# Attention block: score PSUM tiles regrouped into three single-bank buffers each for scores and transposed scores, with semaphore counts per half-slot

A Trainium2 kernel in raw Bass, reviewed for correctness before it was run.

## The reference

~~~python
import numpy as np
import jax
import jax.numpy as jnp
def _softmax(x, axis=-1):
    return jax.nn.softmax(x, axis=axis)
def _gelu(x):
    return jax.nn.gelu(x, approximate=True)
def _silu(x):
    return jax.nn.silu(x)
def _sigmoid(x):
    return jax.nn.sigmoid(x)
def _layernorm(x, axis=-1, eps=1e-05):
    m = jnp.mean(x, axis=axis, keepdims=True)
    v = jnp.var(x, axis=axis, keepdims=True)
    return (x - m) / jnp.sqrt(v + eps)
def _scatter_add(tgt, idx, src, axis=0):
    return tgt.at[idx].add(src)
def _segment_sum(src, seg, n):
    return jax.ops.segment_sum(src, seg, n)
kernel_name = 'mk_xattn_ffn_d2_seqx_r4_dc2b4e'
def setup_inputs(seed: int=0):
    np.random.seed(seed)
    _w = jnp.asarray
    def _rec_inputs():
        import jax
        import jax.numpy as jnp
        _rk = jax.random.key(seed)
        x = -0.0002928 + 1 * jax.random.normal(jax.random.fold_in(_rk, 1), (8, 256, 256), jnp.float32)
        _lenS = 256 - jax.random.randint(jax.random.fold_in(_rk, 7), (8,), 0, max(1, 256 // 4) + 1, jnp.int32)
        _lenS2 = 256 - jax.random.randint(jax.random.fold_in(_rk, 8), (8,), 0, max(1, 256 // 4) + 1, jnp.int32)
        _ctx_1024P = jax.random.normal(jax.random.fold_in(_rk, 11), (8, 16, 256), jnp.float32)
        _ctx_1024c = jax.random.dirichlet(jax.random.fold_in(_rk, 511), 0.3 * jnp.ones((16,), jnp.float32), (8, 256))
        _ctx_1024t = jnp.einsum('bsk,bkd->bsd', _ctx_1024c, _ctx_1024P)
        _ctx_1024t = _ctx_1024t * jax.lax.rsqrt(jnp.mean(jnp.square(_ctx_1024t)) + 1e-12) * 0.953939
        ctx_1024 = -1.39393e-06 + 0.999914 * (_ctx_1024t + 0.3 * jax.random.normal(jax.random.fold_in(_rk, 611), (8, 256, 256), jnp.float32))
        return (x, ctx_1024)
    x, ctx_1024 = _rec_inputs()
    def _L0_xattn_setup():
        import jax, jax.numpy as jnp
        import numpy as np
        D_MODEL = 256
        HEADS = 16
        HEAD_DIM = D_MODEL // HEADS
        key = jax.random.key(seed)
        ks = jax.random.split(key, 11)
        B, S = (2, 512)
        scale = 1.0 / np.sqrt(D_MODEL)
        inp = {'q': jax.random.normal(ks[0], (B, S, D_MODEL), jnp.float32), 'k': jax.random.normal(ks[1], (B, S, D_MODEL), jnp.float32), 'v': jax.random.normal(ks[2], (B, S, D_MODEL), jnp.float32), 'Wq': jax.random.normal(ks[3], (D_MODEL, D_MODEL), jnp.float32) * scale, 'bq': jax.random.normal(ks[4], (D_MODEL,), jnp.float32) * scale, 'Wk': jax.random.normal(ks[5], (D_MODEL, D_MODEL), jnp.float32) * scale, 'bk': jax.random.normal(ks[6], (D_MODEL,), jnp.float32) * scale, 'Wv': jax.random.normal(ks[7], (D_MODEL, D_MODEL), jnp.float32) * scale, 'bv': jax.random.normal(ks[8], (D_MODEL,), jnp.float32) * scale, 'Wo': jax.random.normal(ks[9], (D_MODEL, D_MODEL), jnp.float32) * scale, 'bo': jax.random.normal(ks[10], (D_MODEL,), jnp.float32) * scale}
        return inp
    _L0_xattn_all = _L0_xattn_setup()
    _L0_xattn_in = {k: v for k, v in _L0_xattn_all.items() if k in ('Wq', 'bq', 'Wk', 'bk', 'Wv', 'bv', 'Wo', 'bo')}
    del _L0_xattn_all
    def _L0_ffn_setup():
        import jax, jax.numpy as jnp
        import numpy as np
        E = 8
        H = 256
        I = 256
        TOPK = 2
        key = jax.random.key(seed)
        k1, k2, k3, k4 = jax.random.split(key, 4)
        hidden_states = jax.random.normal(k1, (2, 256, H), dtype=jnp.float32)
        router_weight = jax.random.normal(k2, (E, H), dtype=jnp.float32) * 0.02
        w1 = jax.random.normal(k3, (E, 2 * I, H), dtype=jnp.float32) * 0.02
        w2 = jax.random.normal(k4, (E, H, I), dtype=jnp.float32) * 0.02
        return {'hidden_states': hidden_states, 'router_weight': router_weight, 'w1': w1, 'w2': w2}
    _L0_ffn_all = _L0_ffn_setup()
    _L0_ffn_in = {k: v for k, v in _L0_ffn_all.items() if k in ('router_weight', 'w1', 'w2')}
    del _L0_ffn_all
    def _L1_xattn_setup():
        import jax, jax.numpy as jnp
        import numpy as np
        B, SQ, SK, HID, NH = (4, 512, 512, 256, 16)
        HD = HID // NH
        def _heads(x):
            b, s, _ = x.shape
            return x.reshape(b, s, NH, HD).transpose(0, 2, 1, 3)
        key = jax.random.key(seed)
        ks = jax.random.split(key, 8)
        s = 1.0 / np.sqrt(HID)
        return {'hidden_states': jax.random.normal(ks[0], (B, SQ, HID), jnp.float32), 'context': jax.random.normal(ks[1], (B, SK, HID), jnp.float32), 'Wq': jax.random.normal(ks[2], (HID, HID), jnp.float32) * s, 'bq': jnp.zeros((HID,), jnp.float32), 'Wk': jax.random.normal(ks[3], (HID, HID), jnp.float32) * s, 'bk': jnp.zeros((HID,), jnp.float32), 'Wv': jax.random.normal(ks[4], (HID, HID), jnp.float32) * s, 'bv': jnp.zeros((HID,), jnp.float32)}
    _L1_xattn_all = _L1_xattn_setup()
    _L1_xattn_in = {k: v for k, v in _L1_xattn_all.items() if k in ('Wq', 'bq', 'Wk', 'bk', 'Wv', 'bv')}
    del _L1_xattn_all
    def _L1_ffn_setup():
        import jax, jax.numpy as jnp
        import numpy as np
        B, S, H, E, I, MAX_K, A_HID = (2, 512, 256, 8, 672, 6, 50)
        key = jax.random.key(seed)
        ks = jax.random.split(key, 10)
        sc = 0.02
        return {'hidden_states': jax.random.normal(ks[0], (B, S, H), dtype=jnp.float32), 'router_w': jax.random.normal(ks[1], (E, H), dtype=jnp.float32) * sc, 'actor_w1': jax.random.normal(ks[2], (A_HID, H), dtype=jnp.float32) * sc, 'actor_b1': jnp.zeros((A_HID,), dtype=jnp.float32), 'actor_w2': jax.random.normal(ks[3], (MAX_K, A_HID), dtype=jnp.float32) * sc, 'actor_b2': jnp.zeros((MAX_K,), dtype=jnp.float32), 'gate_w': jax.random.normal(ks[4], (E, I, H), dtype=jnp.float32) * sc, 'up_w': jax.random.normal(ks[5], (E, I, H), dtype=jnp.float32) * sc, 'down_w': jax.random.normal(ks[6], (E, H, I), dtype=jnp.float32) * sc}
    _L1_ffn_all = _L1_ffn_setup()
    _L1_ffn_in = {k: v for k, v in _L1_ffn_all.items() if k in ('router_w', 'actor_w1', 'actor_b1', 'actor_w2', 'actor_b2', 'gate_w', 'up_w', 'down_w')}
    del _L1_ffn_all
    return {'x': x, 'ctx_1024': ctx_1024, 'L0_xattn_Wq': _L0_xattn_in['Wq'], 'L0_xattn_bq': _L0_xattn_in['bq'], 'L0_xattn_Wk': _L0_xattn_in['Wk'], 'L0_xattn_bk': _L0_xattn_in['bk'], 'L0_xattn_Wv': _L0_xattn_in['Wv'], 'L0_xattn_bv': _L0_xattn_in['bv'], 'L0_xattn_Wo': _L0_xattn_in['Wo'], 'L0_xattn_bo': _L0_xattn_in['bo'], 'L0_ffn_router_weight': _L0_ffn_in['router_weight'], 'L0_ffn_w1': _L0_ffn_in['w1'], 'L0_ffn_w2': _L0_ffn_in['w2'], 'L1_xattn_Wq': _L1_xattn_in['Wq'], 'L1_xattn_bq': _L1_xattn_in['bq'], 'L1_xattn_Wk': _L1_xattn_in['Wk'], 'L1_xattn_bk': _L1_xattn_in['bk'], 'L1_xattn_Wv': _L1_xattn_in['Wv'], 'L1_xattn_bv': _L1_xattn_in['bv'], 'L1_ffn_router_w': _L1_ffn_in['router_w'], 'L1_ffn_actor_w1': _L1_ffn_in['actor_w1'], 'L1_ffn_actor_b1': _L1_ffn_in['actor_b1'], 'L1_ffn_actor_w2': _L1_ffn_in['actor_w2'], 'L1_ffn_actor_b2': _L1_ffn_in['actor_b2'], 'L1_ffn_gate_w': _L1_ffn_in['gate_w'], 'L1_ffn_up_w': _L1_ffn_in['up_w'], 'L1_ffn_down_w': _L1_ffn_in['down_w']}
def reference(x, ctx_1024, L0_xattn_Wq, L0_xattn_bq, L0_xattn_Wk, L0_xattn_bk, L0_xattn_Wv, L0_xattn_bv, L0_xattn_Wo, L0_xattn_bo, L0_ffn_router_weight, L0_ffn_w1, L0_ffn_w2, L1_xattn_Wq, L1_xattn_bq, L1_xattn_Wk, L1_xattn_bk, L1_xattn_Wv, L1_xattn_bv, L1_ffn_router_w, L1_ffn_actor_w1, L1_ffn_actor_b1, L1_ffn_actor_w2, L1_ffn_actor_b2, L1_ffn_gate_w, L1_ffn_up_w, L1_ffn_down_w):
    import jax
    import jax.numpy as jnp
    def _L0_xattn_ref(q, k, v, Wq, bq, Wk, bk, Wv, bv, Wo, bo):
        import jax, jax.numpy as jnp
        import numpy as np
        D_MODEL = 256
        HEADS = 16
        HEAD_DIM = D_MODEL // HEADS
        B, S, _ = q.shape
        inv_sqrt_d = 1.0 / np.sqrt(HEAD_DIM).astype(np.float32)
        def split_heads(x):
            return x.reshape(B, S, HEADS, HEAD_DIM).transpose(0, 2, 1, 3)
        qw = split_heads(q @ Wq + bq)
        kw = split_heads(k @ Wk + bk)
        vw = split_heads(v @ Wv + bv)
        scores = jnp.einsum('bhqd,bhkd->bhqk', qw, kw) * inv_sqrt_d
        weights = jax.nn.softmax(scores, axis=-1)
        ctx = jnp.einsum('bhqk,bhkd->bhqd', weights, vw)
        ctx = ctx.transpose(0, 2, 1, 3).reshape(B, S, D_MODEL)
        return ctx @ Wo + bo
    def _L0_ffn_ref(hidden_states, router_weight, w1, w2):
        import jax, jax.numpy as jnp
        import numpy as np
        E = 8
        H = 256
        I = 256
        TOPK = 2
        orig_shape = hidden_states.shape
        h = hidden_states.reshape(-1, H)
        T = h.shape[0]
        logits = h @ router_weight.T
        top_logits, top_idx = jax.lax.top_k(logits, TOPK)
        scores = jax.nn.softmax(top_logits.astype(jnp.float32), axis=-1)
        combine = jnp.zeros((T, E), dtype=jnp.float32)
        combine = combine.at[jnp.arange(T)[:, None], top_idx].add(scores)
        out = jnp.zeros((T, H), dtype=h.dtype)
        for e in range(E):
            gu = h @ w1[e].T
            gate, up = (gu[:, :I], gu[:, I:])
            inter = jax.nn.silu(gate) * up
            out = out + combine[:, e:e + 1] * (inter @ w2[e].T)
        return out.reshape(orig_shape)
    def _L1_xattn_ref(hidden_states, context, Wq, bq, Wk, bk, Wv, bv):
        import jax, jax.numpy as jnp
        import numpy as np
        B, SQ, SK, HID, NH = (4, 512, 512, 256, 16)
        HD = HID // NH
        def _heads(x):
            b, s, _ = x.shape
            return x.reshape(b, s, NH, HD).transpose(0, 2, 1, 3)
        q = _heads(hidden_states @ Wq + bq)
        k = _heads(context @ Wk + bk)
        v = _heads(context @ Wv + bv)
        scores = jnp.einsum('bhqd,bhkd->bhqk', q, k) / jnp.sqrt(jnp.float32(HD))
        probs = jax.nn.softmax(scores, axis=-1)
        ctx = jnp.einsum('bhqk,bhkd->bhqd', probs, v)
        return ctx.transpose(0, 2, 1, 3).reshape(hidden_states.shape[0], -1, NH * HD)
    def _L1_ffn_ref(hidden_states, router_w, actor_w1, actor_b1, actor_w2, actor_b2, gate_w, up_w, down_w):
        import jax, jax.numpy as jnp
        import numpy as np
        B, S, H, E, I, MAX_K, A_HID = (2, 512, 256, 8, 672, 6, 50)
        probs = jax.nn.softmax(jnp.einsum('bsh,eh->bse', hidden_states, router_w).astype(jnp.float32), axis=-1)
        a_h = jax.nn.gelu(jnp.einsum('bsh,ah->bsa', hidden_states, actor_w1) + actor_b1)
        actor_logits = jnp.clip(jnp.einsum('bsa,ka->bsk', a_h, actor_w2) + actor_b2, -30.0, 30.0)
        sampled_k = jnp.argmax(actor_logits, axis=-1) + 1
        order = jnp.argsort(-probs, axis=-1)
        rank = jnp.argsort(order, axis=-1)
        mask = rank < sampled_k[..., None]
        scores = jnp.where(mask, probs, 0.0).astype(hidden_states.dtype)
        out = jnp.zeros_like(hidden_states)
        for e in range(E):
            g = jnp.einsum('bsh,ih->bsi', hidden_states, gate_w[e])
            u = jnp.einsum('bsh,ih->bsi', hidden_states, up_w[e])
            y = jnp.einsum('bsi,hi->bsh', jax.nn.silu(g) * u, down_w[e])
            out = out + scores[..., e:e + 1] * y
        return out
    x = x + _L0_xattn_ref(_layernorm(x, axis=-1), ctx_1024, ctx_1024, L0_xattn_Wq, L0_xattn_bq, L0_xattn_Wk, L0_xattn_bk, L0_xattn_Wv, L0_xattn_bv, L0_xattn_Wo, L0_xattn_bo)
    x = x + _L0_ffn_ref(_layernorm(x, axis=-1), L0_ffn_router_weight, L0_ffn_w1, L0_ffn_w2)
    x = x + _L1_xattn_ref(_layernorm(x, axis=-1), ctx_1024, L1_xattn_Wq, L1_xattn_bq, L1_xattn_Wk, L1_xattn_bk, L1_xattn_Wv, L1_xattn_bv)
    x = x + _L1_ffn_ref(_layernorm(x, axis=-1), L1_ffn_router_w, L1_ffn_actor_w1, L1_ffn_actor_b1, L1_ffn_actor_w2, L1_ffn_actor_b2, L1_ffn_gate_w, L1_ffn_up_w, L1_ffn_down_w)
    return x
_drawn_inputs = setup_inputs
def setup_inputs(seed=0):
    import zlib
    import numpy as np
    out = dict(_drawn_inputs(seed))
    spreads = {'L1_xattn_bq': (0.0, 0.474),
     'L1_xattn_bk': (0.0, 0.8),
     'L1_xattn_bv': (0.0, 0.1),
     'L1_ffn_actor_b1': (0.0, 0.1),
     'L1_ffn_actor_b2': (0.0, 0.8)}
    factors = {'L0_xattn_bq': 5.271,
     'L0_xattn_bk': 8.0,
     'L0_ffn_router_weight': 6.666,
     'L0_ffn_w1': 5.807,
     'L0_ffn_w2': 5.821,
     'L1_ffn_router_w': 8.0,
     'L1_ffn_gate_w': 8.0,
     'L1_ffn_up_w': 8.0,
     'L1_ffn_down_w': 8.0}
    for name, (base, spread) in spreads.items():
        noise = np.random.default_rng([zlib.crc32(name.encode()), seed]).standard_normal(out[name].shape)
        drawn = base * np.exp(spread * noise) if base else spread * noise
        out[name] = jnp.asarray(drawn.astype(out[name].dtype))
    for name, factor in factors.items():
        out[name] = (out[name] * factor).astype(out[name].dtype)
    return out
~~~

## The kernel before

This version passed the check below.

Parts that the change does not touch are left out, as marked.

~~~python
import concourse.bass as bass
from concourse import mybir
from contextlib import ExitStack
F32 = mybir.dt.float32
F32R = mybir.dt.float32r
BF16 = mybir.dt.bfloat16
I32 = mybir.dt.int32
ALU = mybir.AluOpType
ACT = mybir.ActivationFunctionType
AXX = mybir.AxisListType.X
P = 128
B, S, D = 8, 256, 256
T = B * S
NT = T // P
TB = S // P
FC = D // P
NH, HD = 16, 16
NP = NH // 2
KR = 3 * HD
VW = 32
EPS = 1e-5
SCORE_SCALE = 0.25
GROUPS = 4
STEPS = 7
NBUF = 4
DIRECT = 2
LEAD = 12
class Mem:
    held = []
    def __init__(self, nc, tag):
        self.nc, self.tag, self.stack = nc, tag, ExitStack()
    def __enter__(self):
        return self
    def __exit__(self, *a):
        self.stack.close()
    def sb(self, name, shape, dt=F32):
        return self.stack.enter_context(self.nc.sbuf_tensor(f"{self.tag}_{name}", shape, dt))
    def ps(self, name, shape, dt=F32):
        return self.stack.enter_context(self.nc.psum_tensor(f"{self.tag}_{name}", shape, dt))
    def sem(self, name):
        Mem.held.append(self.nc.alloc_semaphore(f"{self.tag}_{name}"))
        return Mem.held[-1]
    @staticmethod
    def release(nc):
        nc.clear_and_free_semaphores(Mem.held)
        Mem.held = []
        nc.all_engine_barrier()
    def sems(self, name, n=2):
        return [self.sem(f"{name}{i}") for i in range(n)]
class Chain:
    def __init__(self, eng, sem):
        self.eng, self.sem, self.n = eng, sem, 0
    def step(self, ins):
        self.n += 1
        ins.then_inc(self.sem, 1)
    def wait(self):
        self.eng.wait_ge(self.sem, self.n)
def loop(eng, n, body):
    body(0)
    with eng.Fori(1, n) as i:
        body(i)
def wait(eng, sem, value):
    if not (isinstance(value, int) and value <= 0):
        eng.wait_ge(sem, value)
class Norm:
    def __init__(self, m):
        self.st = m.sb("st", [P, NT, 6])
        self.mv = m.sb("mv", [P, NT, 2])
        self.ve = m.sb("ve", [P, NT])
        self.root_sb = m.sb("root", [P, NT])
        self.y = m.sb("y", [P, NT])
        self.z = m.sb("z", [P, NT])
# ... lines 73 to 99 left out
    def normalise(self, act, out, x_sb, tile, g):
        act.wait_ge(self.steps, STEPS * (g + 1))
        return act.activation(out, x_sb[:, tile, :], ACT.Identity, bias=self.shift[:, tile:tile + 1],
                              scale=self.rstd[:, tile:tile + 1])
    def root(self, act, g):
        tiles = slice(NT // GROUPS * g, NT // GROUPS * (g + 1))
# ... lines 106 to 112 left out
class Operands:
    def __init__(self, m, parts):
        self.parts = parts
        self.qs = [m.sb(f"qs{n}", [P, NP, S], F32R) for n in range(NBUF)]
        self.ks = [m.sb(f"ks{n}", [P, NP, S], F32R) for n in range(NBUF)]
        self.q_in, self.k_in = m.sems("q_in", NBUF), m.sems("k_in", NBUF)
    def kinds(self, n):
        return (self.qs, (0, 0, 1)) if n == 0 else (self.ks, (0, 1, 0))
    def stack(self, sp, n, b, part, j, src, done):
        bufs, kinds = self.kinds(n)
        for r, kind in enumerate(kinds):
            if kind == part:
                row = 64 * j + HD * r
                sp.dma_start(bufs[b % NBUF][row:row + HD, :, :].bitcast(F32), src).then_inc(done, 16)
    def load(self, sp, b):
        for n, done in enumerate((self.q_in, self.k_in)):
            for j in range(2):
                for part in range(2):
                    src = self.parts[2 * n + part][b, j].rearrange("(d p) s -> d p s", p=NP)
                    self.stack(sp, n, b, part, j, src, done[b % NBUF])
    def load_ones(self, sp, ones, done):
        for n in range(NBUF):
            for j in range(2):
                row = 64 * j + KR
                sp.dma_start(self.ks[n][row:row + 1, :, :].bitcast(F32), ones[:]).then_inc(done, 16)
    def wait(self, eng, b):
        loads = b // NBUF + (b % NBUF >= DIRECT)
        if loads:
            eng.wait_ge(self.q_in[b % NBUF], 96 * loads)
            eng.wait_ge(self.k_in[b % NBUF], 96 * loads)
def three_products(pe, out, lhs, rhs, terms, start, stop):
    n = len(terms)
    for a, t in enumerate(terms):
        lh, ll = lhs[0](t), lhs[1](t)
        rh, rl = rhs[0](t), rhs[1](t)
        pe.matmul(out, lh, rh, start=start and a == 0, stop=False)
        pe.matmul(out, ll, rh, start=False, stop=False)
        last = pe.matmul(out, lh, rl, start=False, stop=stop and a == n - 1)
    return last
def project(nc, tag, x_sb, c_sb, ctx_sb, va, ident, his, los, srcs, bqk, bv, operands, first=None, acc=None):
    H = B // 2
    GT = NT // GROUPS
    nw = len(srcs)
    with Mem(nc, tag) as m:
# ... lines 157 to 162 left out
        bqk_sb = m.sb("bqk", [P, 4])
        ones = m.sb("ones", [NP, S])
        xn = [m.sb(f"xn{u}", [P, TB, D]) for u in range(2)]
        norm = Norm(m)
        xh = [m.sb(f"xh{u}", [P, FC, S], F32R) for u in range(2)]
# ... lines 168 to 171 left out
        qkl = [[m.sb(f"{n}l{u}", [P, 2, S], F32R) for u in range(2)] for n in "qk"]
        pt = [m.ps(f"pt{u}", [P, FC, S]) for u in range(2)]
        pq = [[m.ps(f"p{n}{u}", [P, 2, S]) for u in range(2)] for n in "qk"]
        pv = [m.ps(f"pv{u}", [P, TB, D]) for u in range(2)]
        biases, ones_made, zeroed, ident_made = (m.sem(n) for n in ("biases", "ones_made", "zeroed", "ident_made"))
        w_in, w_hi, w_lo = m.sems("w_in", nw), m.sem("w_hi"), m.sem("w_lo")
# ... lines 178 to 189 left out
        def stored_by(i):
            return 16 * (6 * min(i, DIRECT // 2) + 2 * max(i - DIRECT // 2, 0))
        def rounds(body):
            for i in range(H):
# ... lines 194 to 196 left out
        with nc.Block() as block:
            @block.sync
            def _(sp):
                def weight(n):
                    sp.dma_start(raws[n], srcs[n].rearrange("(c p) n -> p c n", p=P)).then_inc(w_in[n], 16)
                def rows(ap, g):
                    return ap[g * GT * P:(g + 1) * GT * P, :].rearrange("(n p) d -> p n d", p=P)
                def context(i):
                    cols = slice(2 * S * i, 2 * S * (i + 1))
                    sp.dma_start(c_sb[:, :, cols], first[1][:, cols].rearrange("(c p) t -> p c t", p=P)).then_inc(c_in[i], 16)
                def tokens(g):
                    x = x_sb[:, GT * g:GT * (g + 1), :]
                    if first is not None:
                        sp.dma_start(x, rows(first[0], g)).then_inc(x_in[g], 16)
                    else:
                        sp.dma_start(x, rows(acc[0], g)).then_inc(x_in[g], 16)
                        sp.dma_start(halves[g], rows(acc[1], g)).then_inc(x_in[g], 16)
                weight(0)
                if first is not None:
# ... lines 216 to 243 left out
                operands.load_ones(sp, ones, ones_in)
                sp.wait_ge(ones_in, 16 * 2 * NBUF)
                for n in range(2):
                    for u in range(2):
# ... lines 248 to 264 left out
            def _(dve):
# ... lines 266 to 282 left out
                def values(i, u):
                    dve.wait_ge(v_mm[u], i + 1)
                    for t in range(TB):
                        dve.tensor_tensor(
                            va[:, 2 * (2 * i + u) + t, :, 0:HD],
                            pv[u][:, t, :].rearrange("p (h d) -> p h d", h=NH),
                            bvb[:].rearrange("p (h d) -> p h d", h=NH), ALU.add).then_inc(v_ready[u], 1)
                if first is not None:
                    dve.memset(va[:, :, :, HD:VW], 1.0).then_inc(va_ones, 1)
# ... lines 292 to 299 left out
                def batches(i, last):
                    for u in range(2):
                        end = last and u == 1
                        dve.wait_ge(xh_ready[u], i + 1)
                        dve.tensor_tensor(xl[u][:], pt[u][:], xh[u][:], ALU.subtract).then_inc(xl_ready[u], 1)
                        if u == 0 and not last:
                            total(i + 1)
                            norm.statistics(dve, x_sb, i + 1)
# ... lines 308 to 315 left out
            def _(act):
# ... lines 317 to 325 left out
                def normalise(i, u):
                    wait(act, xt_ready[u], i)
                    for t in range(TB):
                        norm.normalise(act, xn[u][:, t, :], x_sb, TB * (2 * i + u) + t, i).then_inc(xn_ready[u], 1)
                split(0)
                split(1)
# ... lines 332 to 336 left out
                def batches(i, last):
                    for u in range(2):
                        act.wait_ge(xt_ready[u], i + 1)
                        wait(act, mm_ready[0][u], i)
                        act.activation(xh[u][:], pt[u][:], ACT.Copy).then_inc(xh_ready[u], 1)
                        if u == 0 and not last:
                            norm.root(act, i + 1)
                        if not (last and u == 1):
                            normalise(*after(i, u))
                            high(1, *after(i, u))
# ... lines 347 to 351 left out
            def _(pe):
# ... lines 353 to 355 left out
                        last = three_products(
                            pe, pq[n][u][:, j, :],
                            (lambda c: wh[:, c, j * P:(j + 1) * P], lambda c: wl[:, c, j * P:(j + 1) * P]),
                            (lambda c: ah[:, c, :], lambda c: al[:, c, :]), range(FC), True, True)
                    last.then_inc(mm_ready[n][u], 1)
                def of_context(i, u):
                    pe.wait_ge(cl_ready[u], i + 1)
                    qk(1, wkh, wkl, ch[u], cl[u], i, u)
                    if i == 0:
                        pe.wait_ge(w_lo, 2)
                    wait(pe, v_ready[u], 2 * i)
                    for t in range(TB):
                        last = three_products(
                            pe, pv[u][:, t, :],
                            (lambda c: ch[u][:, c, t * P:(t + 1) * P], lambda c: cl[u][:, c, t * P:(t + 1) * P]),
                            (lambda c: wvh[:, c, :], lambda c: wvl[:, c, :]), range(FC), True, True)
                    last.then_inc(v_mm[u], 1)
                pe.wait_ge(w_lo, 1)
                of_context(0, 0)
                if first is not None:
                    pe.wait_ge(ident_made, 1)
                def batches(i, last):
                    for u in range(2):
                        pe.wait_ge(xn_ready[u], 2 * i + 2)
                        wait(pe, xl_ready[u], i)
                        for t in range(TB):
                            for c in range(FC):
                                done = pe.transpose(pt[u][:, c, t * P:(t + 1) * P], xn[u][:, t, c * P:(c + 1) * P], ident[:])
                        done.then_inc(xt_ready[u], 1)
                        if not (last and u == 1):
                            of_context(*after(i, u))
                        if i == 0:
                            pe.wait_ge(w_lo, 3)
                        pe.wait_ge(xl_ready[u], i + 1)
                        qk(0, wqh, wql, xh[u], xl[u], i, u)
                rounds(batches)
def attend(nc, tag, x_sb, ctx_sb, va, ident, operands, bias=None):
    SLOTS = B * NP
    with Mem(nc, tag) as m:
        qs, ks = operands.qs, operands.ks
        pT = [m.sb(f"pT{n}", [P, 2, TB, S]) for n in range(4)]
        mx = [m.sb(f"mx{n}", [P, TB, NH]) for n in range(2)]
        nm = [m.sb(f"nm{n}", [NH, S], F32R) for n in range(2)]
        oT = [m.sb(f"oT{n}", [P, 2, 2 * S]) for n in range(2)]
        rs = m.sb("rs", [P, TB, NH])
        sc = [m.ps(f"sc{n}", [P, TB, S]) for n in range(2)]
        sT = [m.ps(f"sT{n}", [P, 2, 2 * S]) for n in range(2)]
        po = m.ps("po", [P, 2, S])
        pf = m.ps("pf", [P, 512])
        sc_mm, sc_max = m.sem("sc_mm"), m.sem("sc_max")
        mT_mm, nm_made, m_in = m.sem("mT_mm"), m.sem("nm_made"), m.sems("m_in", NBUF)
        sT_mm, exped = m.sem("sT_mm"), m.sem("exped")
        pv_mm, o_out = m.sem("pv_mm"), m.sem("o_out")
        oT_mm, recip, normed = m.sem("oT_mm"), m.sem("recip"), m.sem("normed")
        bias_in, added = m.sem("bias_in"), m.sem("added")
        bias_sb = m.sb("bias", [P, D]) if bias is not None else None
        with nc.Block() as block:
            @block.sync
            def _(sp):
                if bias is not None:
                    sp.dma_start(bias_sb[:], bias.partition_broadcast(P)).then_inc(bias_in, 16)
                def maxima(b):
                    n = b % NBUF
                    sp.wait_ge(nm_made, b + 1)
                    for j in range(2):
                        row = 64 * j + KR
                        sp.dma_start(qs[n][row:row + 1, :, :].bitcast(F32), nm[b % 2][NP * j:NP * j + NP, :].bitcast(F32)).then_inc(m_in[n], 16)
                for b in range(DIRECT, NBUF):
                    operands.load(sp, b)
                for b in range(B):
                    maxima(b)
                    if b + 2 in range(NBUF, B):
                        sp.wait_ge(sT_mm, NP * (b + 2 - NBUF + 1))
                        operands.load(sp, b + 2)
            @block.gpsimd
            def _(pool):
                if bias is not None:
                    pool.wait_ge(bias_in, 16)
                for k in range(NT):
                    if bias is None:
                        pool.wait_ge(normed, k + 1)
                    pool.tensor_tensor(x_sb[:, k, :], x_sb[:, k, :],
                                       ctx_sb[:, k, :] if bias is None else bias_sb[:], ALU.add)
            @block.tensor
            def _(pe):
                def scores(n, j):
                    b, p = divmod(n, NP)
                    if p == 0 and j == 0:
                        operands.wait(pe, b)
                    rows = slice(64 * j, 64 * j + KR)
                    if n >= 1:
                        pe.wait_ge(sc_max, 2 * (n - 1) + j + 1)
                    for qt in range(TB):
                        last = pe.matmul(sc[j][:, qt, :], qs[b % NBUF][rows, p, qt * P:(qt + 1) * P],
                                         ks[b % NBUF][rows, p, :], start=True, stop=True)
                    last.then_inc(sc_mm, 1)
                def maxima_T(b):
                    pe.wait_ge(sc_max, 2 * NP * (b + 1))
                    for qt in range(TB):
                        last = pe.transpose(pf[0:NH, qt * P:(qt + 1) * P], mx[b % 2][:, qt, :], ident[:])
                    last.then_inc(mT_mm, 1)
                def scores_T(t, j):
                    b, p = divmod(t, NP)
                    if p == 0 and j == 0:
                        pe.wait_ge(m_in[b % NBUF], 32 * (b // NBUF + 1))
                    if t >= 2 and j == 0:
                        pe.wait_ge(exped, t - 1)
                    rows = slice(64 * j, 64 * j + KR + 1)
                    for kt in range(TB):
                        last = pe.matmul(sT[t % 2][:, j, kt * S:(kt + 1) * S],
                                         ks[b % NBUF][rows, p, kt * P:(kt + 1) * P],
                                         qs[b % NBUF][rows, p, :], start=True, stop=True)
                    if j == 1:
                        last.then_inc(sT_mm, 1)
                def values(g):
                    b, gb = divmod(g, NP // 2)
                    pe.wait_ge(exped, 2 * g + 2)
                    if g % 2 == 0 and g >= 2:
                        pe.wait_ge(o_out, g // 2)
                    for kt in range(TB):
                        for c in range(4):
                            last = pe.matmul(po[32 * c:32 * c + VW, g % 2, :], va[:, TB * b + kt, 4 * gb + c, :],
                                             pT[(2 * g + c // 2) % 4][:, c % 2, kt, :],
                                             start=(kt == 0), stop=(kt == TB - 1))
                    last.then_inc(pv_mm, 1)
                def outputs_T(b, qt):
                    pe.wait_ge(o_out, 2 * b + 2)
                    for g in range(4):
                        last = pe.transpose(pf[:, g * P:(g + 1) * P],
                                            oT[b % 2][:, g // 2, (g % 2) * S + qt * P:(g % 2) * S + (qt + 1) * P], ident[:])
                    last.then_inc(oT_mm, 1)
                shared = None
                for what, k in pe_order(SLOTS):
                    if what in ("mT", "oT"):
                        if shared is not None:
                            pe.wait_ge(nm_made if shared[0] == "mT" else normed, shared[1] + 1)
                        shared = what, k
                    if what == "sT":
                        scores_T(k // 2, k % 2)
                    elif what == "sc":
                        scores(k // 2, k % 2)
                    elif what == "mT":
                        maxima_T(k)
                    elif what == "pv":
                        values(k)
                    else:
                        outputs_T(k // TB, k % TB)
            @block.vector
            def _(dve):
                for n in range(SLOTS + LEAD + 6):
                    if n < SLOTS:
                        b, p = divmod(n, NP)
                        for j in range(2):
                            dve.wait_ge(sc_mm, 2 * n + j + 1)
                            if p == 0 and j == 0 and b >= 2:
                                dve.wait_ge(mT_mm, b - 1)
                            dve.tensor_reduce(mx[b % 2][:, :, NP * j + p], sc[j][:], AXX, ALU.max).then_inc(sc_max, 1)
                    if n >= 9 and (n - 9) % NP == 0 and (n - 9) // NP < B:
                        b = (n - 9) // NP
                        dve.wait_ge(mT_mm, b + 1)
                        if b >= 2:
                            dve.wait_ge(m_in[(b - 2) % NBUF], 32 * ((b - 2) // NBUF + 1))
                        dve.tensor_scalar(nm[b % 2][:], pf[0:NH, 0:S], -1.0, None, ALU.mult).then_inc(nm_made, 1)
                    t = n - LEAD
                    for qt in range(TB):
                        if t >= NP + 3 + qt and (t - NP - 3 - qt) % NP == 0 and (t - NP - 3 - qt) // NP < B:
                            k = TB * ((t - NP - 3 - qt) // NP) + qt
                            o = pf[:].rearrange("p (h w) -> p h w", w=VW)
                            dve.wait_ge(oT_mm, k + 1)
                            if k >= 1:
                                dve.wait_ge(normed, k)
                            dve.reciprocal(rs[:, k % 2, :], o[:, :, HD]).then_inc(recip, 1)
                            dve.wait_ge(recip, k + 1)
                            dve.tensor_tensor(ctx_sb[:, k, :].rearrange("p (h d) -> p h d", h=NH), o[:, :, 0:HD],
                                              rs[:, k % 2, :].unsqueeze(2).to_broadcast([P, NH, HD]),
                                              ALU.mult).then_inc(normed, 1)
            @block.scalar
            def _(act):
                for t in range(SLOTS + 2):
                    if t < SLOTS:
                        act.wait_ge(sT_mm, t + 1)
                        if t >= 4:
                            act.wait_ge(pv_mm, (t - 4) // 2 + 1)
                        act.activation(pT[t % 4][:].rearrange("p a b s -> p a (b s)"), sT[t % 2][:], ACT.Exp,
                                       scale=SCORE_SCALE).then_inc(exped, 1)
                    if t >= 5 and (t - 5) % 4 == 0 and (t - 5) // 4 < 2 * B:
                        h = (t - 5) // 4
                        act.wait_ge(pv_mm, 2 * h + 2)
                        if h >= 4 and h % 2 == 0:
                            act.wait_ge(oT_mm, TB * (h // 2 - 1))
                        act.activation(oT[(h // 2) % 2][:, h % 2, :], po[:].rearrange("p g s -> p (g s)"),
                                       ACT.Copy).then_inc(o_out, 1)
def pe_order(slots):
    order = []
    for n in range(slots + LEAD + 6):
        t = n - LEAD
        for j in range(2):
            if 0 <= t < slots:
                order.append(("sT", 2 * t + j))
            if n < slots:
                order.append(("sc", 2 * n + j))
        if n >= 9 and (n - 9) % NP == 0 and (n - 9) // NP < B:
            order.append(("mT", (n - 9) // NP))
        if t >= 3 and (t - 3) % 2 == 0 and (t - 3) // 2 < slots // 2:
            order.append(("pv", (t - 3) // 2))
        for qt in range(TB):
            k = t - NP - 3 - qt
            if k >= 0 and k % NP == 0 and k // NP < B:
                order.append(("oT", TB * (k // NP) + qt))
    return order
def project_out(nc, tag, x_sb, ctx_sb, ident, w):
    with Mem(nc, tag) as m:
        wh, wl = w
        ch = [m.sb(f"ch{u}", [P, FC, S], F32R) for u in range(2)]
        cl = [m.sb(f"cl{u}", [P, FC, S], F32R) for u in range(2)]
        pt = [m.ps(f"pt{u}", [P, FC, S]) for u in range(2)]
        po = [m.ps(f"po{u}", [P, TB, D]) for u in range(2)]
        t_mm, h_ready, l_ready = m.sems("t_mm"), m.sems("h_ready"), m.sems("l_ready")
        o_mm, added = m.sems("o_mm"), m.sems("added")
        with nc.Block() as block:
            @block.tensor
            def _(pe):
                for b in range(B + 1):
                    if b < B:
                        u, i = b % 2, b // 2
                        wait(pe, l_ready[u], i)
                        for t in range(TB):
                            for c in range(FC):
                                last = pe.transpose(pt[u][:, c, t * P:(t + 1) * P],
                                                    ctx_sb[:, TB * b + t, c * P:(c + 1) * P], ident[:])
                        last.then_inc(t_mm[u], 1)
                    if b >= 1:
                        u, i = (b - 1) % 2, (b - 1) // 2
                        pe.wait_ge(l_ready[u], i + 1)
                        wait(pe, added[u], i)
                        for t in range(TB):
                            last = three_products(
                                pe, po[u][:, t, :],
# ... lines 594 to 604 left out
            def _(dve):
                for b in range(B + 1):
# ... lines 607 to 610 left out
                    if b >= 1:
                        u, i = (b - 1) % 2, (b - 1) // 2
                        dve.wait_ge(o_mm[u], i + 1)
                        x = x_sb[:, TB * (b - 1):TB * b, :]
                        dve.tensor_tensor(x, po[u][:], x, ALU.add).then_inc(added[u], 1)
NE = 8
PAIR = 2 * P
HI = T // P
KINDS = 5
COLS = 2 * NE * (T // PAIR)
PAD_COLS = COLS + HI
AK = 6
# ... lines 623 to 629 left out
def route(nc, tag, x_sb, ident, tables, weights, rows, acc, router, actor=None):
    A = actor["w1n"] if actor else 0
    R = NE + A
    with Mem(nc, tag) as m:
# ... lines 634 to 639 left out
        V = m.sb("value", [P, NT, NE])
        W = m.sb("w", [P, NT, NE])
        M = m.sb("mask", [P, NT, NE])
# ... lines 643 to 665 left out
        rowf = m.sb("rowf", [P, PAD_COLS])
        pt = [m.ps(f"pt{u}", [P, 512]) for u in range(2)]
        pl = [m.ps(f"pl{u}", [P, 512]) for u in range(2)]
        pcount = m.ps("pcount", [P, 2, NT, NE])
        ptab = m.ps("ptab", [P, NE, P])
        if actor:
            b1 = m.sb("b1", [P, A])
# ... lines 673 to 694 left out
        with nc.Block() as block:
            @block.sync
            def _(sp):
# ... lines 698 to 711 left out
                sp.wait_ge(xn_made, NT)
                sp.dma_start(rows.rearrange("(n p) d -> p n d", p=P), xn[:]).then_inc(rows_out, 16)
                weights.load(sp, 1)
                sp.wait_ge(acc_out, 16 * (1 + len(acc)))
# ... lines 716 to 740 left out
            def _(act):
# ... lines 742 to 755 left out
                act.wait_ge(to_exp, 1)
                act.activation(V[:], V[:], ACT.Exp).then_inc(from_exp, 1)
                if actor:
                    act.wait_ge(a_in, 1)
# ... lines 760 to 765 left out
                for t in range(NT):
                    act.activation(kind[:, t, :, 0, :], hot_hi[:, t], ACT.Copy, scale=lane1[:, 0:1]).then_inc(number_made, 1)
                    act.activation(kind[:, t, :, 1, :], hot_hi[:, t], ACT.Copy, scale=float(P * t)).then_inc(number_made, 1)
                act.wait_ge(paired, 1)
                firsts = [act.value_load(tables.pairs[0:1, 1, e:e + 1], min_val=0, max_val=(T // PAIR) * NE - 8)
# ... lines 771 to 779 left out
            def _(pe):
# ... lines 781 to 813 left out
                for t in range(NT):
# ... lines 815 to 818 left out
                    for e in range(NE):
                        last = pe.matmul(ptab[:, e, 0:KINDS * HI], hot_lo[t % 3][:, e, :],
                                         kind[:, t, e].rearrange("p k h -> p (k h)"), start=(t == 0 and e % 4 == 0),
                                         stop=(t == NT - 1 and e % 4 == 3), skip_group_check=True)
                    last.then_inc(tab_mm, 1)
            @block.vector
            def _(dve):
# ... lines 826 to 829 left out
                def pairs_by_expert():
                    do(dve.tensor_scalar(cnt[:], cnt[:], PAIR - 1.0, float(PAIR), ALU.add, ALU.max))
                    do(dve.tensor_copy(tables.pairs[:, 0, :], cnt[:]))
                    do(dve.tensor_scalar(tables.pairs[:, 0, :], tables.pairs[:, 0, :], 8, None, ALU.arith_shift_right))
                    do(dve.tensor_copy(cnt[:], tables.pairs[:, 0, :]))
                    do(dve.tensor_tensor(ahead[:, 0], bc(cnt[:].unsqueeze(1), [P, NE, NE]), before[:], ALU.mult))
                    do(dve.tensor_reduce(rank[:, 0, :], ahead[:, 0], AXX, ALU.add))
                    dve.tensor_copy(tables.pairs[:, 1, :], rank[:, 0, :]).then_inc(paired, 1)
                    do(dve.tensor_tensor(rank[:, 0, :], rank[:, 0, :], cnt[:], ALU.add))
# ... lines 839 to 850 left out
                dve.wait_ge(lg_out[1], NT // 2)
                do(dve.tensor_reduce(top[:], lg[:, :, 0:NE], AXX, ALU.max))
                dve.tensor_tensor(V[:], lg[:, :, 0:NE], bc(top[:].unsqueeze(2), [P, NT, NE]), ALU.subtract).then_inc(to_exp, 1)
                if actor:
# ... lines 855 to 857 left out
                if actor:
                    do(dve.tensor_reduce(tot[:], V[:], AXX, ALU.add))
                    do(dve.reciprocal(top[:], tot[:]))
                    do(dve.tensor_tensor(V[:], V[:], bc(top[:].unsqueeze(2), [P, NT, NE]), ALU.mult))
# ... lines 862 to 870 left out
                chain.wait()
                do(dve.tensor_reduce(rank[:], ahead[:], AXX, ALU.add))
                if actor:
                    dve.wait_ge(a2_mm, 1)
                    do(dve.tensor_tensor(al[:], pl[0][:, 0:NT * AK].rearrange("p (t k) -> p t k", k=AK),
                                         bc(b2[:].unsqueeze(1), [P, NT, AK]), ALU.add))
                    do(dve.tensor_scalar(al[:], al[:], -30.0, 30.0, ALU.max, ALU.min))
                    do(dve.tensor_reduce(tot[:], al[:], AXX, ALU.max))
                    do(dve.tensor_tensor(al[:], al[:], bc(tot[:].unsqueeze(2), [P, NT, AK]), ALU.is_equal))
                    dve.wait_ge(lanes_made, 1)
                    do(dve.tensor_tensor(al[:], al[:], bc(number[:].unsqueeze(1), [P, NT, AK]), ALU.mult))
                    do(dve.tensor_reduce(tot[:], al[:], AXX, ALU.min))
                    do(dve.tensor_scalar(tot[:], tot[:], AK + 1.0, None, ALU.add))
                    dve.tensor_tensor(M[:], rank[:], bc(tot[:].unsqueeze(2), [P, NT, NE]), ALU.is_lt).then_inc(masked, 1)
                    dve.wait_ge(masked, 1)
                    do(dve.tensor_tensor(W[:], V[:], M[:], ALU.mult))
                else:
                    dve.tensor_scalar(M[:], rank[:], 2.0, None, ALU.is_lt).then_inc(masked, 1)
                    dve.wait_ge(masked, 1)
                    do(dve.tensor_tensor(W[:], V[:], M[:], ALU.mult))
                    do(dve.tensor_reduce(tot[:], W[:], AXX, ALU.add))
                    do(dve.reciprocal(top[:], tot[:]))
                    do(dve.tensor_tensor(W[:], W[:], bc(top[:].unsqueeze(2), [P, NT, NE]), ALU.mult))
# ... lines 894 to 933 left out
                do(dve.tensor_tensor(found[:], packed[:, 0, :], packed[:, 1, :], ALU.add))
                do(dve.tensor_scalar(tables.gather[:], found[:], -1.0, 0.0, ALU.add, ALU.max))
                do(dve.tensor_scalar(rowf[:], found[:], 0.0, spare[:, 0:1], ALU.is_equal, ALU.mult))
                do(dve.tensor_tensor(rowf[:], rowf[:], found[:], ALU.add))
# ... lines 938 to 965 left out
def experts(nc, tag, ident, tables, rows, acc, weights):
    NC, cw, inner = weights.NC, weights.cw, weights.inner
    gh, gl, dh, dl = weights.gh, weights.gl, weights.dh, weights.dl
    with Mem(nc, tag) as m:
# ... lines 970 to 978 left out
        ys = m.sb("ys", [P, 2, D])
        px = m.ps("px", [P, FC, PAIR])
        NG = min(NC, 3)
        lagged = NC <= NG
        pg = [m.ps(f"pg{n}", [P, 2, PAIR]) for n in range(NG)]
        py = m.ps("py", [P, 2, D])
        index_made, gathered, scattered = m.sem("index_made"), m.sem("gathered"), m.sems("scattered")
        settled = m.sem("settled")
# ... lines 987 to 1002 left out
        with nc.Block() as block:
# ... lines 1004 to 1009 left out
            def _(pool):
# ... lines 1011 to 1013 left out
                def gather(q, k):
                    pool.tensor_copy(gidx[:], tables.gather[:, bass.ds(2 * q, 2)]).then_inc(index_made, 1)
                    settle(index_made, k)
                    for t in range(2):
                        pool.indirect_dma_start(out=xg[:, t, :], out_offset=None, in_=rows,
                                                in_offset=bass.IndirectOffsetOnAxis(ap=gidx[:, t:t + 1], axis=0)
                                                ).then_inc(gathered, 16)
                def scatter(q, k):
# ... lines 1022 to 1026 left out
                    for t in range(2):
                        if t == 1 and len(acc) == 1:
                            settle(scattered[0], 16 * q + 32)
                        pool.indirect_dma_start(out=acc[t % len(acc)], out_offset=bass.IndirectOffsetOnAxis(ap=sidx[:, t:t + 1], axis=0),
# ... lines 1031 to 1055 left out
            def _(pe):
# ... lines 1057 to 1076 left out
                def down(e, q):
                    n = e % 2
                    for c in range(NC):
                        pe.wait_ge(hl_made, NC * q + c + 1)
                        for t in range(2):
                            cols = slice(t * P, (t + 1) * P)
                            for k, (a, b) in enumerate(((hh, dh[n]), (hl, dh[n]), (hh, dl[n]))):
                                last = pe.matmul(py[:, t, :], a[:, c, cols], b[:, c, :], start=(c == 0 and t == 0 and k == 0),
                                                 stop=(c == NC - 1 and k == 2), skip_group_check=True)
                    last.then_inc(y_mm, 1)
                def pair(e, q):
# ... lines 1088 to 1106 left out
            def _(act):
# ... lines 1108 to 1116 left out
                def opening(e, q):
                    if not lagged and e >= 1:
                        act.wait_ge(y_mm, q)
                    pair(e, q, split=e + 1 < NE)
# ... lines 1121 to 1140 left out
            def _(dve):
# ... lines 1142 to 1181 left out
                if lagged:
                    weigh(last_pair(dve, NE - 1))
def moe(nc, tag, x_sb, ident, rows, acc, router, actor, gu, dn, inner, cw):
    with Mem(nc, tag) as m:
        tables = Tables(m)
        weights = Weights(m, gu, dn, inner, cw)
        route(nc, tag + "route", x_sb, ident, tables, weights, rows, acc, router, actor)
        experts(nc, tag + "experts", ident, tables, rows, acc, weights)
def attention(nc, tag, x_sb, c_sb, va, ident, scratch, weights, bqk, bv, bo=None, first=None, acc=None):
    with Mem(nc, tag) as m:
# ... lines 1192 to 1200 left out
def build(nc, a, out):
    Mem.held = []
    scratch = [nc.dram_tensor(n, (B, 2, P, S), F32, kind="Internal").ap() for n in ("qh", "ql", "kh", "kl")]
    rows = [nc.dram_tensor(f"rows{n}", (T, D), F32, kind="Internal").ap() for n in range(2)]
    acc = [[nc.dram_tensor(f"acc{t}", (T + P, D), F32, kind="Internal").ap() for t in range(2)], [out]]
    with Mem(nc, "all") as m:
        ident = m.sb("ident", [P, P])
        x_sb = m.sb("x", [P, NT, D])
        with Mem(nc, "attn") as t:
            c_sb = t.sb("c", [P, FC, T])
            va = t.sb("va", [P, NT, NH, VW])
            attention(nc, "a0", x_sb, c_sb, va, ident, scratch, [a[w + "0"] for w in ("wk", "wv", "wq", "wo")],
                      a["bqk0"], a["bv0"], a["bo0"], first=(a["x"], a["ctx_t"]))
            moe(nc, "m0", x_sb, ident, rows[0], acc[0], a["router0"], None, a["gu0"], a["dn0"], I0, P)
            Mem.release(nc)
            attention(nc, "a1", x_sb, c_sb, va, ident, scratch, [a[w + "1"] for w in ("wk", "wv", "wq")],
# ... lines 1217 to 1236 left out
def kernel(**inputs):
# ... lines 1238 to 1242 left out
    aps = {k: nc.dram_tensor(f"in_{k}", x.shape, mybir.dt.from_np(x.dtype), kind="ExternalInput").ap()
           for k, x in arrays.items()}
    out = nc.dram_tensor("out", (T + P, D), F32, kind="ExternalOutput").ap()
# ... lines 1246 to 1249 left out
~~~

## The change

The attention phase held two one-bank tiles for the max pass and two two-bank tiles for the transposed scores. The change gives each of the two streams a ring of three one-bank tiles, indexed by `h = 2 * n + j`, so PSUM stays at eight banks while the matmuls of the max pass can run further ahead of the reductions. The exponential is split into one instruction per half-slot, so a bank returns to the tensor engine as soon as its half is read. Waits on `sT_mm` and `exped` are rescaled to count halves.

~~~diff
--- before.py
+++ after.py
@@ -23,8 +23,9 @@
 GROUPS = 4
 STEPS = 7
 NBUF = 4
 DIRECT = 2
+BANKS = 3
 LEAD = 12
 class Mem:
     held = []
     def __init__(self, nc, tag):
@@ -397,10 +398,10 @@
         mx = [m.sb(f"mx{n}", [P, TB, NH]) for n in range(2)]
         nm = [m.sb(f"nm{n}", [NH, S], F32R) for n in range(2)]
         oT = [m.sb(f"oT{n}", [P, 2, 2 * S]) for n in range(2)]
         rs = m.sb("rs", [P, TB, NH])
-        sc = [m.ps(f"sc{n}", [P, TB, S]) for n in range(2)]
-        sT = [m.ps(f"sT{n}", [P, 2, 2 * S]) for n in range(2)]
+        sc = [m.ps(f"sc{n}", [P, TB, S]) for n in range(BANKS)]
+        sT = [m.ps(f"sT{n}", [P, TB * S]) for n in range(BANKS)]
         po = m.ps("po", [P, 2, S])
         pf = m.ps("pf", [P, 512])
         sc_mm, sc_max = m.sem("sc_mm"), m.sem("sc_max")
         mT_mm, nm_made, m_in = m.sem("mT_mm"), m.sem("nm_made"), m.sems("m_in", NBUF)
@@ -424,9 +425,9 @@
                     operands.load(sp, b)
                 for b in range(B):
                     maxima(b)
                     if b + 2 in range(NBUF, B):
-                        sp.wait_ge(sT_mm, NP * (b + 2 - NBUF + 1))
+                        sp.wait_ge(sT_mm, NH * (b + 2 - NBUF + 1))
                         operands.load(sp, b + 2)
             @block.gpsimd
             def _(pool):
                 if bias is not None:
@@ -442,12 +443,13 @@
                     b, p = divmod(n, NP)
                     if p == 0 and j == 0:
                         operands.wait(pe, b)
                     rows = slice(64 * j, 64 * j + KR)
-                    if n >= 1:
-                        pe.wait_ge(sc_max, 2 * (n - 1) + j + 1)
+                    h = 2 * n + j
+                    if h >= BANKS:
+                        pe.wait_ge(sc_max, h - BANKS + 1)
                     for qt in range(TB):
-                        last = pe.matmul(sc[j][:, qt, :], qs[b % NBUF][rows, p, qt * P:(qt + 1) * P],
+                        last = pe.matmul(sc[h % BANKS][:, qt, :], qs[b % NBUF][rows, p, qt * P:(qt + 1) * P],
                                          ks[b % NBUF][rows, p, :], start=True, stop=True)
                     last.then_inc(sc_mm, 1)
                 def maxima_T(b):
                     pe.wait_ge(sc_max, 2 * NP * (b + 1))
@@ -457,20 +459,20 @@
                 def scores_T(t, j):
                     b, p = divmod(t, NP)
                     if p == 0 and j == 0:
                         pe.wait_ge(m_in[b % NBUF], 32 * (b // NBUF + 1))
-                    if t >= 2 and j == 0:
-                        pe.wait_ge(exped, t - 1)
+                    h = 2 * t + j
+                    if h >= BANKS:
+                        pe.wait_ge(exped, h - BANKS + 1)
                     rows = slice(64 * j, 64 * j + KR + 1)
                     for kt in range(TB):
-                        last = pe.matmul(sT[t % 2][:, j, kt * S:(kt + 1) * S],
+                        last = pe.matmul(sT[h % BANKS][:, kt * S:(kt + 1) * S],
                                          ks[b % NBUF][rows, p, kt * P:(kt + 1) * P],
                                          qs[b % NBUF][rows, p, :], start=True, stop=True)
-                    if j == 1:
-                        last.then_inc(sT_mm, 1)
+                    last.then_inc(sT_mm, 1)
                 def values(g):
                     b, gb = divmod(g, NP // 2)
-                    pe.wait_ge(exped, 2 * g + 2)
+                    pe.wait_ge(exped, 4 * g + 4)
                     if g % 2 == 0 and g >= 2:
                         pe.wait_ge(o_out, g // 2)
                     for kt in range(TB):
                         for c in range(4):
@@ -508,9 +510,9 @@
                         for j in range(2):
                             dve.wait_ge(sc_mm, 2 * n + j + 1)
                             if p == 0 and j == 0 and b >= 2:
                                 dve.wait_ge(mT_mm, b - 1)
-                            dve.tensor_reduce(mx[b % 2][:, :, NP * j + p], sc[j][:], AXX, ALU.max).then_inc(sc_max, 1)
+                            dve.tensor_reduce(mx[b % 2][:, :, NP * j + p], sc[(2 * n + j) % BANKS][:], AXX, ALU.max).then_inc(sc_max, 1)
                     if n >= 9 and (n - 9) % NP == 0 and (n - 9) // NP < B:
                         b = (n - 9) // NP
                         dve.wait_ge(mT_mm, b + 1)
                         if b >= 2:
@@ -532,13 +534,15 @@
             @block.scalar
             def _(act):
                 for t in range(SLOTS + 2):
                     if t < SLOTS:
-                        act.wait_ge(sT_mm, t + 1)
                         if t >= 4:
                             act.wait_ge(pv_mm, (t - 4) // 2 + 1)
-                        act.activation(pT[t % 4][:].rearrange("p a b s -> p a (b s)"), sT[t % 2][:], ACT.Exp,
-                                       scale=SCORE_SCALE).then_inc(exped, 1)
+                        for j in range(2):
+                            h = 2 * t + j
+                            act.wait_ge(sT_mm, h + 1)
+                            act.activation(pT[t % 4][:, j].rearrange("p b s -> p (b s)"), sT[h % BANKS][:], ACT.Exp,
+                                           scale=SCORE_SCALE).then_inc(exped, 1)
                     if t >= 5 and (t - 5) % 4 == 0 and (t - 5) // 4 < 2 * B:
                         h = (t - 5) // 4
                         act.wait_ge(pv_mm, 2 * h + 2)
                         if h >= 4 and h % 2 == 0:
~~~

## The check

The check is the build for the chip, then a run in the instruction-level simulator with its race detector on. The run must end, and the outputs must be finite and agree with the reference within bounds. The ways it can end:

A. it passes
B. a data race: two accesses to the same memory (SBUF, PSUM or DRAM) that nothing orders, a PSUM bank conflict among them
C. a semaphore race: a wait that different increments can meet, or an increment or clear that is not ordered with a wait and can change what the wait sees
D. deadlock or hang: instructions wait on each other for ever, whether the build finds the cycle, the simulator stops, or the run times out
E. NaN or inf turns up in an output or on the way
F. wrong values: finite, but they differ from the reference by more than the check allows
G. a read of memory that was never written or still holds another tile's data, or an access out of bounds
H. the build refuses the kernel: no space, an operand or instruction that the hardware rules do not allow, or a check of the builder such as low-precision accumulation
I. the chip stops the program with an error

## The review, before the run

**PSUM space.** `sc` is three tiles of `[P, TB, S]`, 512 fp32 or one 2 KiB bank each. `sT` is three of `[P, TB * S]`, also one bank each. With `po` and `pf` the total is 3+3+1+1 = 8 banks, against 2+4+1+1 before. Each matmul output is 256 columns inside one bank.

**`sc` ring.** PE writes `sc[h % BANKS]` after `pe.wait_ge(sc_max, h - BANKS + 1)`. The previous user of that bank is h-3. DVE increments `sc_max` once per reduce in h order, so the reduce of h-3 brings it to h-2, which is the waited value. DVE waits `sc_mm` for `2 * n + j + 1` = h+1 and reads `sc[(2 * n + j) % BANKS]`, so both sides agree.

This wait is one step weaker than before. Nothing leaned on the old one: `mx` reuse is held by `mT_mm`, `pf` by `nm_made`/`normed`, and the operand buffers by `sT_mm`.

**`sT` ring.** PE waits `exped` for h-2, which means exps 0 to h-3 are done. `sT_mm` now rises on every half, and ACT waits for h+1. Every exp increments `exped`, giving 128 in total for 64 slots.

**Row tiles.** With three banks, h and h+3 have opposite j, so one bank alternates between row tiles at partitions 0 and 64. The Trainium skill's PSUM page says two row tiles writing one bank and quadrant at once collide. Here a full read by DVE or ACT separates the two writes. Adjacent halves use different banks.

**`pT`.** `values(g)` reads slots 2g and 2g+1, halves 4g to 4g+3, and waits `exped` for 4g+4. The write of slot t still follows `pe`'s `pv_mm` at `(t - 4) // 2 + 1`, placed before the j loop and so covering both halves. The layout holds: `pT[t % 4][:, j]` flattened is (kt, s), matching `sT[...][:, kt * S:(kt + 1) * S]`, and `values` reads `[:, c % 2, kt, :]`.

**Operand reload.** Sync waits `sT_mm` for `NH * (b + 2 - NBUF + 1)` = 16(b-1). There are 16 increments per batch, so batches 0 to b-2 are finished, and b-2 is the last user of buffer (b+2) % 4. The max-pass matmuls of that batch precede those in PE order.

**Deadlock.** This is the place that deserves the least trust, because the second half of a slot now needs a later exp than before.
- `sT(t,1)` needs `exped` 2t-1, so slot t-1, j=0. ACT needs group (t-5)//2 for that slot, issued at PE slot 2((t-5)//2)+3 ≤ t-2, which is earlier.
- The evacuation at ACT step 4h+5 waits for group 2h+1, issued at PE slot 4h+5. The transposed scores before it need exps only through slot 4h+4, j=0.
- `sT(4h+7,1)` is the first that needs ACT beyond that evacuation, and its group has been issued by then.
- `values(g)` for even g needs the evacuation at ACT step 2g+1 and is issued at PE slot 2g+3, with no cycle.
- The evacuation for batch b needs `oT_mm` of batch b-2, issued at PE slot 8b-4 against ACT step 8b+5.
- Start: h = 0, 1, 2 run free, and h = 3 needs one exp. `values(0)` at t = 3 needs four exps, and ACT slot 4 then needs `values(0)`.
- Sync reaches the wait for 16 after `nm_made` 3 (n = 25), when PE has passed n = 19. Batch 4 is first needed at n = 32.

**Semaphore races.** `sT_mm` and `sc_mm` come only from PE, `exped` only from ACT and `sc_max` only from DVE, so each count has one ordered source.

**Other points.** The reuse of the name `h` in the ACT loop is harmless, since it is reassigned before the evacuation. The arithmetic, scale and max row are unchanged. The part of each bank that is read is fully written before it is read.

Chances: A 94%, B 1.5%, C 0.5%, D 2%, E 0.3%, F 0.7%, G 0.3%, H 0.5%, I 0.2%.

Forecast: A

## The result

The version passed the check.

## Which parts matter

Each of these was run through the same check:

- the change without its part at lines 428 to 428 (from `sp.wait_ge(sT_mm, NP * (b + 2 - NBUF + 1))`) of the kernel before: passed the check
- the change without its part at lines 461 to 472 (from `if t >= 2 and j == 0:`) of the kernel before: was refused by the build ("IndexError: too many indices for AP: access pattern is 2-dimensional, but 3 were indexed /   line 1202, in attention: attend(nc, tag + "attend", x_sb, ctx_sb, va, ident, operands, bo) /   line 440, in attend: @block.tensor")
- the change without its part at lines 512 to 540 (from `dve.tensor_reduce(mx[b % 2][:, :, NP * j + p], sc[j][:], AXX, ALU.max)`) of the kernel before: was refused by the build ("AssertionError: activation free size mismatch: AP[0] has 1024 elements per partition, AP[1] has 512 elements per partition /   line 1214, in build: attention(nc, "a0", x_sb, c_sb, va, ident, scratch, [a[w + "0"] for w in ("wk", "wv", "wq", "wo")], /   line 1200, in attention: attend(nc, tag + "attend", x_sb, ctx_sb, va, ident, operands, bo)")

## Why

The regrouping holds because the producer, the consumer and the reuse wait of each ring now all count in halves, `h = 2 * n + j` or `h = 2 * t + j`.

**`sT` ring.** PE writes `sT[h % BANKS]` after `pe.wait_ge(exped, h - BANKS + 1)`. ACT raises `exped` once per half in h order, so that value means the exp of h-3, the bank's last reader, is done. In the other direction ACT waits `act.wait_ge(sT_mm, h + 1)`, and PE now raises `sT_mm` on every half.

Keeping the old guard `if j == 1:` on that increment would have deadlocked (not run). `sT_mm` would reach 2 after the transposed scores of slots 0 and 1. In PE order comes `scores_T(2, 1)`, h = 5, which waits for `exped` 3 and would make the third increment. In ACT order the third exp, h = 2, waits for `sT_mm` 3. PE would wait for ACT's third exp, and ACT for PE's third increment.

**`sc` ring.** PE waits `sc_max` for h-2, which covers the reduce of h-3. DVE reads `sc[(2 * n + j) % BANKS]`. Left as `sc[j]`, it would have read bank 0 at h = 2, while PE wrote bank 2 (not run).

**`pT` and `values`.** `values(g)` reads halves 4g to 4g+3 and waits `pe.wait_ge(exped, 4 * g + 4)`. This wait matters less often than it looks. `pe_order` puts `values(g)` at t = 2g+3, after `scores_T(2g+3, 1)`, which has already waited for `exped` 4g+5.

Only g = 31 lacks that cover. It sits at t = 65, the last transposed scores are at t = 63, and those waited for 125. With `2 * g + 2` kept, halves 125 to 127 would have had no order against the last group (not run).

**Operand reload.** With `sp.wait_ge(sT_mm, NP * (b + 2 - NBUF + 1))` left at its old value, the version still passed. That wait then asks for 8(b-1) halves, only half of what the old code required.

The cover comes from `maxima(b)`, which runs just before it and waits `sp.wait_ge(nm_made, b + 1)`. That needs `mT` of batch b, which `pe_order` places at n = 9 + 8b, after the transposed scores of t = 8b-3. The last slot of batch b-2, the previous user of the buffer, is 8b-9. It is earlier in PE's stream, and so are its max-pass matmuls. The rescale to `NH` is consistent but not needed with this schedule. By the same count, `nm_made` stops covering it if `LEAD` exceeds 18 (not run).

**Progress.** `scores_T(t, 1)` now needs the exp of slot t-1, j = 0, later than before. ACT's exp there needs group (t-5)//2, issued no later than PE slot t-2. An evacuation at ACT step 4h+5 (h counting evacuations) needs group 2h+1 at PE slot 4h+5, and the transposed scores up to that slot need exps only through slot 4h+4, j = 0. The full run ended, which agrees.

**Shapes.** The other two runs with a part left out were refused by the build: `too many indices for AP` for the PE side, and 1024 against 512 elements per partition when the reduce and exp parts stayed old. They show that the tile shapes must change together. They say nothing of the semaphore values inside those parts.

The runs do not settle which of the remaining waits are needed, since only one semaphore value was tested alone. They also show no timing.

## On a chip

The order between engines rests on semaphores in the code, so the same waits would apply in a chip run; what stays open is the speed and the effect of the chip's own timing. One bank now takes writes from both row tiles in turn, and the Trainium skill's PSUM page says unsynchronised writes from different row tiles to one bank and quadrant collide; by the code, a full DVE or ACT read lies between them. No chip run is shown.

## The review in hindsight

The forecast was right. The deciding step was recounting each wait in halves against its increment, and then checking progress for the one wait that had become stricter, `scores_T(t, 1)` against slot t-1, j = 0.

Its arguments for the operand reload and for `pT` are sound, since each wait it names is sufficient; what it left out is which of those waits are redundant. Under "Operand reload" it names `sT_mm` as the cross-engine wait: "There are 16 increments per batch, so batches 0 to b-2 are finished". The run with the old factor passed, and by the code `nm_made` orders the reload as well.

The review had the fact in hand under "Deadlock", where it says that sync arrives "after `nm_made` 3 (n = 25), when PE has passed n = 19". It used that only to rule out a hang. The same line shows that batch 0, whose transposed scores end at n = 19, is finished before the wait is reached.

It likewise gives the `exped` wait in `values` as the order for `pT`, without noting that `scores_T(2g+3, 1)` already waited for more in every group but the last. Neither point changes the outcome.

## What to carry to other kernels

When the unit of a semaphore changes, recount every wait on it in every engine, the loads on the sync queue included, and check shapes on all sides together; the build caught shapes left behind in two runs here, but accepted a wait left in the old unit. A wait that passes at a weaker value may be covered by another wait in the same stream. Find that cover and the schedule constants it depends on before treating the wait as either needed or spare.
